# A change to a kernel

A Trainium2 kernel in raw Bass. Each change is traced through the code before it is run; then its result is given, and at the end why.

## The inputs

From the reference program:

~~~python
kernel_name = 'mk_decoder_preln_d2_seqx_r8_9c5384'
~~~

The reference program's inputs, by name, type and shape:

~~~text
x: float32 [16, 56, 256]
ctx_1024: float32 [16, 1500, 128]
L0_attn_Wq: float32 [256, 256]
L0_attn_bq: float32 [256]
L0_attn_Wk: float32 [256, 256]
L0_attn_bk: float32 [256]
L0_attn_Wv: float32 [256, 256]
L0_attn_bv: float32 [256]
L0_attn_Wo: float32 [256, 256]
L0_attn_bo: float32 [256]
L0_attn_alibi_slopes: float32 [16]
L0_xattn_Wq: float32 [256, 2048]
L0_xattn_Wk: float32 [128, 2048]
L0_xattn_Wv: float32 [128, 2048]
L0_xattn_Wo: float32 [2048, 256]
L0_xattn_gq: float32 [128]
L0_xattn_gk: float32 [128]
L0_ffn_factors: float32 [8, 256, 256]
L0_ffn_bias: float32 [256]
L1_attn_W_Q: float32 [256, 256]
L1_attn_W_K: float32 [128, 256]
L1_attn_W_V: float32 [128, 256]
L1_attn_W_O: float32 [256, 256]
L1_xattn_Wq: float32 [256, 256]
L1_xattn_bq: float32 [256]
L1_xattn_Wk: float32 [128, 256]
L1_xattn_bk: float32 [256]
L1_xattn_Wv: float32 [128, 256]
L1_xattn_bv: float32 [256]
L1_xattn_Wkv_dca: float32 [128, 512]
L1_xattn_bkv_dca: float32 [512]
L1_xattn_qn_w: float32 [16]
L1_xattn_qn_b: float32 [16]
L1_xattn_kn_w: float32 [16]
L1_xattn_kn_b: float32 [16]
L1_xattn_kn_dca_w: float32 [16]
L1_xattn_kn_dca_b: float32 [16]
L1_xattn_Wo: float32 [256, 256]
L1_xattn_bo: float32 [256]
L1_ffn_gate_w: float32 [16, 256]
L1_ffn_w1: float32 [16, 64, 256]
L1_ffn_w2: float32 [16, 256, 64]
L1_ffn_w3: float32 [16, 64, 256]
L1_ffn_ws_gate: float32 [256, 256]
L1_ffn_ws_up: float32 [256, 256]
L1_ffn_ws_down: float32 [256, 256]
L1_ffn_shared_gate_w: float32 [1, 256]
~~~

## The kernel

This version passes the check below. Parts that the changes do not touch are left out, as marked.

~~~python
from contextlib import ExitStack
import numpy as np
import concourse.bass as bass
from concourse import mybir
from concourse.alu_op_type import AluOpType as ALU
ACT = mybir.ActivationFunctionType
AX = mybir.AxisListType
F32 = mybir.dt.float32
F32R = mybir.dt.float32r
U32 = mybir.dt.uint32
P = 128
B, S, D = 16, 56, 256
R = 2 * S
NT = B // 2
G = 2
SL = 64
H, HD = 16, 16
HM = 8
KC = D // P
W = HM * S
C = 1500
CD = 128
CR = 125
CT = C // CR
NDCA = 16
# ... lines 26 to 29 left out
CHUNK = 3
# ... lines 31 to 36 left out
RING, GROUP = 16, 4
SPLIT, KEY = 3, 6
# ... lines 39 to 41 left out
LAST = SUMS_AT + 3
NARROW = range(3, 8)
Q_BANKS, K_BANKS = (1, 5), (2, 0)
# ... lines 45 to 51 stand in the diff
QW = 4 * S
class Step:
    def __init__(self, sem, n=1):
        self.sem, self.n = sem, n
    def credit(self, eng):
        eng.sem_inc(self.sem, CREDIT * self.n)
    def done(self, index):
# ... lines 59 to 64 stand in the diff
    return CR if layer == 0 else min(CR, C - NDCA - t * CR)
def at_first(b):
    return isinstance(b, int) and b == 0
# ... lines 68 to 72 left out
def batch_at(first, u, lag):
    at = tile_at(first, u, lag)
    return at[0] if at and at[1] == 0 else None
# ... lines 76 to 82 left out
class Buffers:
    def __init__(self, T, PT, va, Km, qT, Z, mx, rc, cx, cT):
        self.T, self.PT, self.va, self.Km, self.qT = T, PT, va, Km, qT
        self.Z, self.mx, self.rc, self.cx, self.cT = Z, mx, rc, cx, cT
def build(nc, a, out):
    ctx = ExitStack()
    with ctx:
# ... lines 90 to 94 left out
        def step(name, n=1):
            s = Step(sem(name), n)
            by_engine[name.split("_")[0]].append(s)
            return s
        PS = ctx.enter_context(nc.psum_tensor("PS", [P, 8, 512], F32))
        x = sb("x", [P, NT, D])
        ident = sb("ident", [P, P])
# ... lines 102 to 115 left out
        keyT = sb("keyT", [P, 3, KC, CR])
# ... lines 117 to 137 left out
        def region(start, size):
            used[start] = 0
            def take(*shape):
                n = int(np.prod(shape))
                at = start + used[start]
# ... lines 143 to 184 left out
        wo_x1 = take(KC, D)
# ... lines 186 to 202 left out
        DCA = Buffers(NDCA, pT_dca, dca_values, take(G, 2, KC, HM * NDCA), take(G, KC, S + SL),
# ... lines 204 to 233 left out
        cxT = take(C)
        cxn = take(CT, CD)
        take = region(M0 + 4 * H * S, KC * D)
        un = take(QW)
# ... lines 238 to 278 left out
        sp_vo, sp_xs = sem("sp_vo"), sem("sp_xs")
# ... lines 280 to 285 left out
        pool_init = sem("pool_init")
# ... lines 287 to 289 left out
        dve_x = step("dve_x")
# ... lines 291 to 304 left out
        pe_cT, act_cT = step("pe_cT"), step("act_cT")
# ... lines 306 to 310 left out
        sp_cxT = [step(f"sp_cxT{c}", 16) for c in range(CT // CHUNK)]
        sp_cxn = [step(f"sp_cxn{c}", 16) for c in range(CT // CHUNK)]
        act_whi, dve_wlo = sem("act_whi"), sem("dve_wlo")
        act_chi, dve_clo, act_qhi, dve_qlo = step("act_chi"), step("dve_clo"), step("act_qhi", 2), step("dve_qlo", 2)
# ... lines 315 to 327 left out
        act_q1, dve_q1m, dve_kmd = step("act_q1"), step("dve_q1m", 2), step("dve_kmd", 2)
        act_yh, pe_vd, dve_vd = sem("act_yh"), sem("pe_vd"), sem("dve_vd")
# ... lines 330 to 341 left out
        def loop(eng, start, end):
            return nc.Fori(start, end, 1, engines=bass.OrderedEngineSet([eng.engine]), hint_back_edge=True)
        block = ctx.enter_context(nc.Block())
        @block.sync
        def _(sp):
# ... lines 347 to 349 left out
            for dst, name in ((ident, "ident"), (wq0, "wq0"), (wk0, "wk0"), (wv0, "wv0"), (bqk0, "bqk0")):
# ... lines 351 to 359 left out
            def context(X):
                def part(b, c):
                    span = slice(c * CHUNK * CR, (c + 1) * CHUNK * CR)
                    sp.dma_start(cxT[:, span], a["ctxT"][b, :, span]).then_inc(sp_cxT[c].sem, 16)
                def part_rows(b, c):
                    span = slice(c * CHUNK * CR, (c + 1) * CHUNK * CR)
                    sp.dma_start(cxn[0:CR, c * CHUNK:(c + 1) * CHUNK, :],
                                 a["ctx"][b, span, :].rearrange("(t r) c -> r t c", r=CR)).then_inc(sp_cxn[c].sem, 16)
                def next_part(b, c):
                    wait(sp, act_chi, (X * B + b - 1) * (CT // CHUNK) + c)
                    wait(sp, dve_clo, (X * B + b - 1) * (CT // CHUNK) + c)
                    part(b, c)
                def next_rows(b, c):
                    wait(sp, pe_pv, (X * B + b - 1) * CT + CHUNK * c + CHUNK - 1)
                    part_rows(b, c)
                def parts(b, rows):
                    for c in range(CT // CHUNK):
# ... lines 377 to 385 stand in the diff
                parts(1, False)
                with loop(sp, 2, B - 1) as b:
                    parts(b, True)
                if X == 0:
                    for c in range(CT // CHUNK):
                        next_rows(B - 2, c)
                    for c in range(CT // CHUNK - 1):
                        next_rows(B - 1, c)
                    sp.wait_ge(sp_vo, 16)
                    for n in range(RING - CT):
                        last = (B - 1) * CT - (RING - CT) + n
                        if n == RING - CT - 1:
                            next_rows(B - 1, CT // CHUNK - 1)
                        wait(sp, pe_pv, last)
                        wait(sp, dve_sum, last)
                        at = slice(n * 2 * W, (n + 1) * 2 * W)
                        sp.dma_start(v_flat[:, at], vo_out[:, at]).then_inc(sp_vo, 16)
# ... lines 403 to 408 left out
            for dst, name in ((wq_x1, "wq_x1"), (wkv_d, "wkv_d"), (wo_x1, "wo_x1"), (ydT, "ydT"),
# ... lines 410 to 414 left out
                sp.dma_start(dst, a[name]).then_inc(sp_w1, 16)
            wait(sp, pe_y, NT + 2 * ROWS_AT[3] + 1)
            sp.dma_start(wop_a, a["wop_x1"][:, 0:3]).then_inc(sp_wop, 16)
# ... lines 418 to 423 stand in the diff
            sp.wait_ge(sp_xs, 16)
            wait(sp, pe_pv, (2 * B - 1) * CT - 1)
            sp.dma_start(x[0:R, :, :].rearrange("p j d -> p (j d)"), x_out).then_inc(sp_xs, 16)
# ... lines 427 to 429 left out
            for j in range(1, NT, G):
                wait(sp, dve_x, 6 * NT + j)
# ... lines 432 to 434 left out
        def _(pe):
            for s in by_engine["pe"]:
                s.credit(pe)
            def norm_T(js, L, bank=0):
                for g, j in enumerate(js):
                    wait(pe, dve_xn, L + j)
                    wait(pe, act_xT, L + j - 1)
                    for k in range(KC):
                        ins = pe.transpose(PS[:, bank, k * R:(k + 1) * R], xn[0:R, g, k * P:(k + 1) * P],
                                           ident[0:R, 0:R])
                    ins.then_inc(pe_xT.sem, 1)
            def project(left, right, row, bank, ready=None, first=0):
                y = PS[0:R, bank, first:first + D]
                if row is not None:
                    at = slice(32 * row, 32 * row + 1)
                    pe.matmul(y, ones[at, 0:R], rows[at, :], start=True, stop=False)
                if ready is not None:
                    wait(pe, *ready)
                for n, (le, ri) in enumerate(zip(left, right)):
                    ins = pe.matmul(y, le, ri, start=(row is None and n == 0), stop=(n == len(left) - 1))
                ins.then_inc(pe_y.sem, 1)
            def self_scores(js, U, J, ready):
                for g, j in enumerate(js):
                    for s, n in ready:
                        wait(pe, s, n + j)
                    wait(pe, act_cT, U + j - G)
                    wait(pe, dve_x, J + j - G)
# ... lines 462 to 477 left out
            def self_probabilities_T(js, U, ready):
                for g, j in enumerate(js):
                    wait(pe, *ready(j))
                    for n in range(2):
                        for p in range(4):
                            h = 2 * (4 * n + p)
                            ins = pe.transpose(PS[:, S_BANKS[g][n], p * P:(p + 1) * P],
                                               SA.Z[:, g, h:h + 2, :].rearrange("p h t -> p (h t)"), ident[:, :])
# ... lines 486 to 496 left out
            def context_out(js, U, V, wout, row):
# ... lines 498 to 502 left out
                for g, j in enumerate(js):
                    project([V.cT[:, g, k] for k in range(KC)], [wout[:, k, :] for k in range(KC)], row, S_BANKS[g][0],
                            ready=(act_cT, U + j))
            pe.wait_ge(sp_w0, 16 * 16)
            pe.wait_ge(pool_init, 7)
# ... lines 508 to 551 left out
            def context_part(X, b, t):
                if t % CHUNK == 0:
                    wait(pe, act_chi, (X * B + b) * (CT // CHUNK) + t // CHUNK)
                    wait(pe, dve_clo, (X * B + b) * (CT // CHUNK) + t // CHUNK)
            def tile_of(t, n_rows):
                return [c[:, t * CR:t * CR + n_rows] for c in (c_hi, c_lo)]
# ... lines 558 to 562 left out
            def keys(b, t, half):
                context_part(0, b, t)
                for n in (0, 1) if half == 0 else (2, 3):
# ... lines 566 to 573 left out
                    three_passes(PS[0:CR, key_bank(t, n), :], tile_of(t, CR), [w[:, n * 512:(n + 1) * 512] for w in (w_hi, w_lo)])\
                        .then_inc(pe_kp.sem, 1)
            def scores(b, t, k):
                K = b * CT + t
                wait(pe, dve_t, K - 1)
                for m in range(2):
                    if t == 0:
                        pe.wait_ge(dve_qlo.sem, dve_qlo.done(b) - 1 + m)
                    ins = three_passes(PS[0:CR, 2 + m, 0:W], tile_of(t, CR), (q_hi[:, m, :], q_lo[:, m, :]))
                ins.then_inc(pe_sx.sem, 1)
            def keys_1(b, t):
# ... lines 585 to 588 left out
                bank = t % 2
                three_passes(PS[0:n_rows, bank, :], tile_of(t, n_rows), (w_hi[:, 0:2 * D], w_lo[:, 0:2 * D]))
                pe.matmul(PS[0:n_rows, bank, 0:D], b_sel[:, 0:n_rows], b_rows, start=False, stop=True, skip_group_check=True)\
                    .then_inc(pe_k1.sem, 1)
            def keys_1T(b, t):
# ... lines 594 to 596 left out
                for m in range(KC):
                    ins = pe.transpose(PS[:, 5, m * CR:m * CR + n_rows],
                                       centred(t)[0:n_rows, m * P:(m + 1) * P], ident[0:n_rows, 0:n_rows])
                ins.then_inc(pe_k1T.sem, 1)
            def scores_1(b, t):
# ... lines 602 to 607 stand in the diff
                ins.then_inc(pe_sx.sem, 1)
            def weighted_values(b, t, k):
                K = (B + b) * CT + t
                p, odd = score_tile(1, k), k // CT % 2
# ... lines 612 to 617 stand in the diff
                    for j in range(4):
                        h = 4 * r + j
                        ins = pe.matmul(PS[32 * j:32 * j + HV, 4, r * S:(r + 1) * S], value_tile(odd, t)[0:n_rows, h, :],
# ... lines 621 to 623 left out
            def sums_to_heads(b):
# ... lines 625 to 627 left out
                pe.matmul(PS[:, 6, 0:QW], zsel[:, :], un, start=True, stop=True).then_inc(pe_zs.sem, 1)
            def weighted_context(b, t, k):
                if t % CHUNK == 0:
                    wait(pe, sp_cxn[t // CHUNK], b)
# ... lines 632 to 635 left out
                for m in range(2):
                    ins = pe.matmul(PS[:, 4 + m, 0:W], cxn[0:CR, t, :], p[0:CR, m * W:(m + 1) * W],
                                    start=(t == 0), stop=(t == CT - 1))
                ins.then_inc(pe_pv.sem, 1)
            def maxima_T(X, b):
# ... lines 641 to 646 left out
                for q in range(7):
                    ins = pe.transpose(PS[:, 6 + q // 4, (q % 4) * CR:(q % 4 + 1) * CR], Mx[0:CR, q * P:(q + 1) * P],
                                       ident[0:CR, 0:CR])
                ins.then_inc(pe_mT.sem, 1)
            def to_all_partitions(col, done):
                for m, chunks in enumerate((range(0, 4), range(4, 7))):
                    if col is mcol:
# ... lines 654 to 656 left out
                    for q in chunks:
                        ins = pe.matmul(PS[:, 6 + m, q % 4 * P:(q % 4 + 1) * P], col[:, q:q + 1].broadcast_to([P, P]), ident[:, :],
                                        start=True, stop=True, skip_group_check=True)
                    ins.then_inc(done[0].sem, 1)
            def sum_columns(b):
# ... lines 662 to 664 left out
                for q in range(7):
                    ins = pe.matmul(PS[:, 7, 4 * CR + q:4 * CR + q + 1], Zs[0:CR, q * P:(q + 1) * P], ones[0:CR, 0:1],
                                    start=True, stop=True, skip_group_check=True)
                ins.then_inc(pe_zc.sem, 1)
            def output_rows(j):
# ... lines 670 to 673 left out
                if s:
                    wait(pe, dve_x, NT + 2 * ROWS_AT[s - 1] + g)
                ot = OTe[j // 3] if j < 4 else OTs[:, g]
                project([ot[:, h, :] for h in range(H)], [vo[:, h, :] for h in range(H)], None, 2 + g)
            def cross_attention(X):
                def slot(first, u):
                    key, score, value = (tile_at(first, u, lag) for lag in (KEY, SCORE, PV))
                    turn, spread, summed, shared = (batch_at(first, u, lag) for lag in (TURN, TURN + 1, SUMS_AT, SUMS_AT + 1))
                    if key and X == 0:
                        keys(key[0], key[1], 0)
                    elif key:
                        keys_1(key[0], key[1])
                    if value:
                        (weighted_context, weighted_values)[X](*value)
                    if X == 1 and tile_at(first, u, KEY + 2):
                        keys_1T(*tile_at(first, u, KEY + 2)[:2])
                    if X == 1 and turn is not None:
                        maxima_T(1, turn)
                    if spread is not None:
                        to_all_partitions(mcol, (pe_mb, X * B + spread))
                    if X == 0 and summed is not None:
                        sum_columns(summed)
                    if X == 0 and shared is not None:
                        to_all_partitions(zcol, (pe_zb, shared))
                    if key and X == 0:
                        keys(key[0], key[1], 1)
                    if score and X == 0:
                        scores(*score)
                    elif score:
                        scores_1(*score[:2])
                    if X == 0 and turn is not None:
                        maxima_T(0, turn)
                    if X == 1 and shared is not None:
                        sums_to_heads(shared)
                    if X == 0 and isinstance(first, int) and first == B and u in EARLY:
                        if EARLY[u] == 0:
                            pe.wait_ge(sp_vo, 16 + 16 * (RING - CT))
# ... lines 711 to 719 stand in the diff
            wait(pe, dve_x, NT - 1)
            value_output(P, wvT_x0, wo_x0, 0)
            pe.wait_ge(dve_setup, 2)
# ... lines 723 to 731 left out
            def query_T(k4):
# ... lines 733 to 735 left out
                for h in range(4):
                    ins = pe.transpose(PS[:, 5 + n % 2, h * R:(h + 1) * R], qn_a[0:R, 4 * n + h, :], ident[0:R, 0:R])
# ... lines 738 to 746 left out
            def next_norm_T(j):
                wait(pe, dve_xn, NT + j)
                wait(pe, act_xT, NT + j - 1)
                for k in range(KC):
                    ins = pe.transpose(PS[:, 0, k * R:(k + 1) * R], xn[0:R, j % G, k * P:(k + 1) * P], ident[0:R, 0:R])
# ... lines 752 to 764 left out
            def mixed(s):
                for g, j in enumerate((G * s, G * s + 1)):
                    wait(pe, act_xT, 2 * NT + (2 if s == 3 else 0) + j)
                    if s:
                        wait(pe, dve_x, NT + 2 * MIX_AT[s - 1] + g)
                    project([xT_mix[:, g, k] for k in range(KC)], [fmix[:, k, :] for k in range(KC)], 1, (4, 7)[g])
            def dca_value_heads(n):
# ... lines 772 to 776 left out
                ins.then_inc(pe_vd, 1)
# ... lines 778 to 818 left out
            for n in range(2):
# ... lines 820 to 822 left out
                for m in range(KC):
                    ins = pe.transpose(PS[:, 1, m * P:(m + 1) * P], kd[:, n, m * P:(m + 1) * P], ident[:, :])
# ... lines 825 to 828 left out
            wait(pe, dve_x, NT + 2 * ROWS_AT[3] + 1)
            front_1((0, 1), True)
            norm_T((6, 7), 2 * NT + 2, bank=3)
            mixed(3)
            wait(pe, dve_x, 3 * NT - 1)
# ... lines 834 to 841 left out
            def dca_queries_T(js):
                for g, j in enumerate(js):
                    wait(pe, dve_q1n, j)
                    for k in range(KC):
                        ins = pe.transpose(PS[:, Q_BANKS[g], k * R:(k + 1) * R], qs[0:R, g, k * P:(k + 1) * P], ident[0:R, 0:R])
# ... lines 847 to 863 left out
            with loop(pe, 0, NT // G - 1) as i:
                tiles(i, True)
            tiles(NT // G - 1, False)
            def dca_scores(js):
                for g, j in enumerate(js):
                    wait(pe, act_q1, j)
                    wait(pe, dve_kmd, j)
                    wait(pe, dve_x, 4 * NT + (j if j < G else j - 2 * G) - G)
                    for b in range(2):
                        for m in range(KC):
                            at = m * HM * NDCA
                            ins = pe.matmul(PS[SL * b:SL * b + SL, S_BANKS[g][0], at:at + HM * NDCA],
                                            DCA.qT[:, g, m, S * b:S * b + SL], DCA.Km[:, g, b, m], start=True, stop=True,
                                            skip_group_check=True)
# ... lines 878 to 885 stand in the diff
                    wait(pe, act_cT, 2 * NT + j - G)
                    for m in range(KC):
                        ins = pe.transpose(PS[:, S_BANKS[g][1], m * P:(m + 1) * P], DCA.Z[:, g, m * P:(m + 1) * P], ident[:, :])
                    ins.then_inc(pe_pTd.sem, 1)
            def dca_weighted(js):
                for g, j in enumerate(js):
                    wait(pe, act_pTd, j)
                    for b in range(2):
                        for m in range(KC):
                            ins = pe.matmul(PS[SL * b:SL * b + SL, S_BANKS[g][0], m * HM * HV:(m + 1) * HM * HV],
                                            DCA.PT[:, g, m, SL * b:SL * b + SL], DCA.va[:, 2 * j + b, m, :],
                                            start=True, stop=True, skip_group_check=True)
                    ins.then_inc(pe_o.sem, 1)
            def dca_context_T(js):
                for g, j in enumerate(js):
                    wait(pe, dve_cx, 2 * NT + j)
                    for k in range(KC):
                        ins = pe.transpose(PS[:, S_BANKS[g][1], k * P:(k + 1) * P], DCA.cx[:, g, k * P:(k + 1) * P], ident[:, :])
                    ins.then_inc(pe_cT.sem, 1)
            for i in range(NT // G):
                js, after = pair(i), pair(i + 1)
                if after:
                    dca_queries(after)
# ... lines 909 to 912 left out
                if pair(i + 2):
                    if i > 0:
                        wait(pe, dve_x, 4 * NT + js[0] - 1)
                    norm_T(pair(i + 2), 4 * NT)
                dca_weighted(js)
                dca_context_T(js)
# ... lines 919 to 930 stand in the diff
                wait(pe, dve_ot, B + 2 * j + 1)
                wait(pe, dve_x, 5 * NT + j - 2)
                project([Qall[:, 2 * j, 0, r * R:(r + 1) * R] for r in range(4)], wop_x1, None, 2 + j % 2)
            pe.wait_ge(sp_moe, 3 * 16)
            wait(pe, dve_x, 6 * NT - 1)
            def expert_norm_T(j):
                wait(pe, dve_xn, 5 * NT + j)
                wait(pe, act_xT, 5 * NT + j - 1)
                wait(pe, dve_x, 6 * NT + j - 3)
                for k in range(KC):
                    ins = pe.transpose(PS[:, 0, k * R:(k + 1) * R], xn[0:R, j % G, k * P:(k + 1) * P], ident[0:R, 0:R])
# ... lines 942 to 957 left out
            def hidden_T(j):
                wait(pe, dve_h, j)
                for n in range(3):
                    if n == 0:
                        wait(pe, act_xT, 5 * NT + min(j + 2, NT - 1))
                        wait(pe, dve_x, 6 * NT + j - 1)
# ... lines 964 to 967 left out
                    for c in range(4 * n, min(4 * n + 4, FA // P)):
                        ins = pe.transpose(PS[:, 7 if n == 1 else 0, (c % 4) * R:(c % 4 + 1) * R],
                                           hm[0:R, j % G, c * P:(c + 1) * P], ident[0:R, 0:R])
                    ins.then_inc(pe_hT.sem, 1)
            def experts_out(j):
                wait(pe, act_hT, j)
                project([hT[:, j % G, c] for c in range(FA // P)], [w2[:, c, :] for c in range(FA // P)], None, 0)
# ... lines 975 to 986 left out
        def _(act):
            for s in by_engine["act"]:
                s.credit(act)
            def norm_T(js, L, to=xT, bank=0):
# ... lines 991 to 994 left out
            def self_values(js, U, pairs):
                for g, j in enumerate(js):
                    wait(act, pe_v, U + j)
                    for e in range(2):
                        at = slice(SL * e, SL * e + S)
# ... lines 1000 to 1016 left out
            def context_out(js, U, V, bias):
                for g, j in enumerate(js):
# ... lines 1019 to 1021 left out
                    if bias is not None:
                        act.activation(to[:, 0], c[:, 0], ACT.Identity, bias=bias[:, 0:1])
                        act.activation(to[:, 1], c[:, 1], ACT.Identity, bias=bias[:, 1:2]).then_inc(act_cT.sem, 1)
                    else:
                        act.copy(to, c).then_inc(act_cT.sem, 1)
            act.wait_ge(pool_init, 7)
# ... lines 1028 to 1033 left out
            def tiles(i, more):
                js = [i * G + g for g in range(G)]
                after = [j + G for j in js]
                self_values(js, 0, PAIRS)
                if more:
                    norm_T(after, 0)
# ... lines 1040 to 1042 left out
                if more:
                    queries_0(after)
# ... lines 1045 to 1048 left out
            with loop(act, 0, NT // G - 1) as i:
# ... lines 1050 to 1056 left out
            def squares(b, t, half):
                K = b * CT + t
                for n in (0, 1) if half == 0 else (2, 3):
                    wait(act, pe_kp, K * 4 + n)
                    if n in SUMMED[t]:
                        i = sum(SUMS[:t]) + SUMMED[t].index(n)
                        wait(act, dve_ss, b * sum(SUMS) + i - 2)
                        act.activation(sqr[0:CR, i % 2, :], PS[0:CR, key_bank(t, n), :], ACT.Square).then_inc(act_sq.sem, 1)
                    else:
                        wait(act, pool_vek, K - 2)
                        done = b * sum(ACC) + sum(ACC[:t]) + 4 * (n // 2)
                        for h in range(4):
                            wait(act, act_scrap, done + h - 2)
                            act.activation(scrap[h % 2][0:CR, :], PS[0:CR, key_bank(t, n), h * XD:(h + 1) * XD], ACT.Square,
                                           accum_out=ssr[0:CR, t % 2, 4 * n + h:4 * n + h + 1]).then_inc(act_scrap.sem, 1)
            def key_squares_1(b, t, odd):
                n_rows = rows_in(1, t)
                bank = t % 2
                wait(act, pe_k1, b * CT + t)
                wait(act, dve_k1ss, b * CT + t - 1)
                act.activation(squared[0:n_rows, :, 0:HD], PS[0:n_rows, bank, 0:D].rearrange("p (h d) -> p h d", h=H),
                               ACT.Square, scale=HD ** -0.5).then_inc(act_k1s.sem, 1)
                wait(act, pe_k1T, b * CT + t - 3)
                act.copy(centred(t)[0:n_rows, :], PS[0:n_rows, bank, 0:D]).then_inc(act_k1c.sem, 1)
                wait(act, pe_pv, (B + b - 2) * CT + t)
                act.copy(value_tile(odd, t)[0:n_rows, :, 1:HV],
                         PS[0:n_rows, bank, D:2 * D].rearrange("p (h d) -> p h d", h=H)).then_inc(act_v.sem, 1)
            def keys_T(b, t):
                n_rows = rows_in(1, t)
                wait(act, pe_k1T, b * CT + t)
                wait(act, pe_sx, B * CT + b * CT + t - 3)
                act.activation(keyT[:, t % 3, :, 0:n_rows], PS[:, 5, 0:KC * CR].rearrange("p (m r) -> p m r", m=KC)[:, :, 0:n_rows],
                               ACT.Identity, scale=lncol[:, 2:3], bias=lncol[:, 3:4]).then_inc(act_k1T.sem, 1)
# ... lines 1090 to 1095 stand in the diff
                   .then_inc(act_t.sem, 1)
            def split_context(X, b, c):
                span = slice(c * CHUNK * CR, (c + 1) * CHUNK * CR)
                wait(act, sp_cxT[c], X * B + b)
                last = (b - 1) * CT + CHUNK * c + CHUNK - 1
                if X == 0 and not at_first(b):
                    wait(act, pe_sx, last)
                elif X == 1 and not at_first(b):
                    wait(act, pe_k1, last)
                act.copy(c_hi[:, span], cxT[:, span]).then_inc(act_chi.sem, 1)
            def split_queries(b):
                if not at_first(b):
# ... lines 1108 to 1118 left out
            def keep_maxima(X, b):
                u = X * B + b
                if X == 0 and not at_first(b):
                    wait(act, pool_d, u * CT - 1)
                if X == 1 or not at_first(b):
                    wait(act, dve_d, u * CT - 1)
                for m, n in enumerate((512, 2 * W - 512)):
                    act.wait_ge(pe_mb.sem, pe_mb.done(u) - 1 + m)
                    act.copy(Mb[0:CR, m * 512:m * 512 + n], PS[0:CR, 6 + m, 0:n]).then_inc(act_mb.sem, 1)
# ... lines 1128 to 1131 left out
            def keep_outputs(X, b):
# ... lines 1133 to 1136 left out
                else:
                    wait(act, dve_ot, B + b - 1)
                    act.copy(un, PS[:, 4, 0:QW]).then_inc(act_un.sem, 1)
            def stage_early(j):
                if j == 0:
                    wait(act, dve_ss, B * sum(SUMS) - 1)
                    wait(act, dve_clo, B * (CT // CHUNK) - 1)
# ... lines 1144 to 1151 left out
            def cross_attention(X):
                def slot(first, u):
                    key, less, value = (tile_at(first, u, lag) for lag in (KEY, EXP, PV))
                    spread, shared, queries = (batch_at(first, u, lag) for lag in (TURN + 1, SUMS_AT + 1, SCORE))
                    if X == 0 and queries is not None:
                        split_queries(queries)
                    if key and X == 0:
                        squares(key[0], key[1], 0)
                    elif key:
                        key_squares_1(key[0], key[1], key[2] // CT % 2)
                    if spread is not None:
                        keep_maxima(X, spread)
                    if less and X == 0 and less[1] == 0:
                        probabilities(X, *less)
                    if key and X == 0:
                        squares(key[0], key[1], 1)
# ... lines 1168 to 1175 stand in the diff
                        probabilities(X, *less)
                    if X == 1 and tile_at(first, u, SCORE):
                        keep_scores(*tile_at(first, u, SCORE))
                    if value and value[1] == CT - 1:
                        keep_outputs(X, value[0])
                    if X == 0 and isinstance(first, int) and first == B and u + 2 in EARLY:
                        stage_early(EARLY[u + 2])
                for u in range(GROUP * CT):
                    slot(0, u)
                with loop(act, 1, B // GROUP) as i:
                    for u in range(GROUP * CT):
                        slot(i * GROUP, u)
                for u in range(LAST):
                    slot(B, u)
# ... lines 1190 to 1248 left out
            norm_T((6, 7), 2 * NT + 2, to=xT_mix, bank=3)
            act.wait_ge(pool_init, 13)
# ... lines 1251 to 1254 left out
            def dca_queries_T(js):
                for g, j in enumerate(js):
                    wait(act, pe_q1T, j)
                    wait(act, dve_q1m, j - G)
                    act.activation(DCA.qT[:, g, :, 0:R], PS[:, Q_BANKS[g], 0:KC * R].rearrange("p (m r) -> p m r", m=KC),
# ... lines 1260 to 1276 left out
            with loop(act, 0, NT // G - 1) as i:
                tiles(i, True)
            tiles(NT // G - 1, False)
            for i in range(NT // G):
# ... lines 1281 to 1286 stand in the diff
                for g, j in enumerate(js):
                    wait(act, pe_pTd, j)
                    act.copy(DCA.PT[:, g], PS[:, S_BANKS[g][1], 0:KC * P].rearrange("p (m q) -> p m q", m=KC))\
                       .then_inc(act_pTd.sem, 1)
                if pair(i + 2):
                    norm_T(pair(i + 2), 4 * NT)
# ... lines 1293 to 1300 stand in the diff
                act.copy(xT[:, j % G], PS[:, 0, 0:KC * R].rearrange("p (k r) -> p k r", k=KC)).then_inc(act_xT.sem, 1)
            def hidden_T(j):
                for n in range(3):
                    act.wait_ge(pe_hT.sem, pe_hT.done(j) - 2 + n)
# ... lines 1305 to 1322 left out
        def _(dve):
            for s in by_engine["dve"]:
                s.credit(dve)
            def norm_stats(js, L, J):
                for g, j in enumerate(js):
                    if J > 0:
                        wait(dve, dve_x, J - NT + j)
# ... lines 1330 to 1345 left out
            def less_largest(js, U, V, banks, largest, z):
                for g, j in enumerate(js):
                    s = banks(g).rearrange("p m (h t) -> p m h t", h=HM)
# ... lines 1349 to 1371 left out
            def add_rows(js, J, banks=(2, 2), first=(0, 0)):
                for g, j in enumerate(js):
                    wait(dve, pe_y, J + j)
                    dve.tensor_tensor(x[0:R, j, :], x[0:R, j, :], PS[0:R, banks[g], first[g]:first[g] + D], ALU.add)\
                       .then_inc(dve_x.sem, 1)
            dve.wait_ge(sp_w0, 16 * 16)
            dve.wait_ge(sp_x, 16)
            dve.wait_ge(pool_init, 7)
# ... lines 1380 to 1392 left out
            def tiles(i, more):
                js = [i * G + g for g in range(G)]
                after = [j + G for j in js]
# ... lines 1396 to 1427 left out
            def scores(b, t, k):
# ... lines 1429 to 1434 left out
                dve.tensor_tensor(score_tile(0, k)[0:CR].rearrange("p (m h s) -> p m h s", m=2, h=HM),
                                  PS[0:CR, 2:4, 0:W].rearrange("p m (h s) -> p m h s", h=HM),
                                  by_head(rkr[0:CR, t % 6, :]), ALU.mult).then_inc(dve_t.sem, 1)
            def running_maximum(X, b, t, k):
# ... lines 1439 to 1445 left out
                if t == 0:
                    wait(dve, pe_mT, X * B + b - 1)
                    dve.tensor_copy(Mx[0:CR, :], s).then_inc(dve_mxr.sem, 1)
# ... lines 1449 to 1451 left out
            def sum_probabilities(b, t, k):
# ... lines 1453 to 1455 left out
                if t == 0:
                    wait(dve, pe_zc, b - 1)
                    dve.tensor_copy(Zs[0:CR, :], p).then_inc(dve_sum.sem, 1)
                else:
                    wait(dve, dve_sum, K - 1)
                    dve.tensor_tensor(Zs[0:CR, :], Zs[0:CR, :], p, ALU.add).then_inc(dve_sum.sem, 1)
# ... lines 1462 to 1470 left out
            def reciprocal_sums(u):
                wait(dve, pe_zc, u)
                dve.reciprocal(zcol[:, 0:7], PS[:, 7, 4 * CR:4 * CR + 7]).then_inc(dve_zcol.sem, 1)
            def outputs_1(b, odd):
                wait(dve, pe_zs, b)
                dve.reciprocal(rzb, PS[:, 6, 0:QW]).then_inc(dve_zr.sem, 1)
# ... lines 1477 to 1479 left out
                dve.tensor_tensor(o, un.rearrange("p (r s) -> p r s", r=4), rzb.rearrange("p (r s) -> p r s", r=4), ALU.mult)\
# ... lines 1481 to 1486 left out
            def split_context(X, b, c):
                span = slice(c * CHUNK * CR, (c + 1) * CHUNK * CR)
                wait(dve, act_chi, (X * B + b) * (CT // CHUNK) + c)
                dve.tensor_tensor(c_lo[:, span], cxT[:, span], c_hi[:, span].bitcast(F32), ALU.subtract)\
                   .then_inc(dve_clo.sem, 1)
# ... lines 1492 to 1515 left out
            def row_added(j):
                s = j // G
                wait(dve, pe_y, NT + 2 * (ROWS_AT[s] - s) + j)
                dve.tensor_tensor(x[0:R, j, :], x[0:R, j, :], PS[0:R, 2 + j % G, 0:D], ALU.add).then_inc(dve_x.sem, 1)
            def cross_attention(X):
                def slot(first, u):
                    key, score, less, value = (tile_at(first, u, lag) for lag in (KEY, SCORE, LESS, PV))
                    turn, summed, done, queries = (batch_at(first, u, lag) for lag in (TURN, SUMS_AT, SUMS_AT + 2, SCORE))
                    if X == 0 and queries is not None:
                        split_queries(queries)
                    if key and X == 0:
                        key_norms(key[0], key[1])
                    if X == 1 and tile_at(first, u, KEY + 2):
                        normal_keys(*tile_at(first, u, KEY + 2)[:2])
                    if key and X == 1:
                        key_sums(key[0], key[1])
                    if X == 1 and turn is not None:
                        maxima(B + turn)
# ... lines 1534 to 1541 stand in the diff
                        sum_probabilities(*value)
                    if X == 0 and score:
                        scores(*score)
                    if X == 0 and turn is not None:
                        maxima(turn)
                    if X == 0 and score:
                        running_maximum(X, *score)
                    if X == 1:
                        ahead = tile_at(first, u, SCORE + 1)
                        if ahead and ahead[1] < CT - 1:
                            running_maximum(X, *ahead)
                        if score and score[1] == CT - 1:
                            running_maximum(X, *score)
                    if X == 0 and isinstance(first, int) and first == B and u - 2 in EARLY:
                        row_added(EARLY[u - 2])
                    if done is not None and X == 0:
                        outputs(X, done)
                    elif done is not None:
                        outputs_1(done, (u - SUMS_AT - 2) // CT % 2)
                for u in range(GROUP * CT):
                    slot(0, u)
                with loop(dve, 1, B // GROUP) as i:
                    for u in range(GROUP * CT):
                        slot(i * GROUP, u)
                for u in range(LAST):
                    slot(B, u)
# ... lines 1568 to 1617 left out
            def centre(v, n, at):
                v = v.rearrange("p (n d) -> p n d", d=HD)
                dve.wait_ge(dve_setup, at)
                dve.tensor_reduce(mean[:, 0:n], v, AX.X, ALU.add).then_inc(dve_setup, 1)
                dve.wait_ge(dve_setup, at + 1)
                dve.tensor_scalar(mean[:, 0:n], mean[:, 0:n], 1.0 / HD, None, ALU.mult).then_inc(dve_setup, 1)
                dve.wait_ge(dve_setup, at + 2)
                dve.tensor_tensor(v, v, mean[:, 0:n].unsqueeze(2).broadcast_to([P, n, HD]), ALU.subtract)\
                   .then_inc(dve_setup, 1)
            def dca_value_heads(n):
                dve.wait_ge(pe_vd, n + 1)
# ... lines 1629 to 1678 left out
            dve.wait_ge(pool_init, 13)
# ... lines 1680 to 1712 left out
            def dca_masked_keys(js):
                for g, j in enumerate(js):
                    for b in range(2):
                        dve.tensor_tensor(DCA.Km[:, g, b].rearrange("p m (h t) -> p m h t", h=HM),
# ... lines 1717 to 1720 left out
            def tiles(i, more):
                js = [i * G + g for g in range(G)]
                after = [j + G for j in js]
                if more:
                    wait(dve, dve_x, 3 * NT - 1)
                    norm(after, 3 * NT, 0)
# ... lines 1727 to 1729 left out
                if more:
                    rotate(after)
# ... lines 1732 to 1743 left out
                add_rows(js, 3 * NT, banks=(3, 6))
            with loop(dve, 0, NT // G - 1) as i:
                tiles(i, True)
            tiles(NT // G - 1, False)
            def dca_less_largest(g, j):
                s = PS[:, S_BANKS[g][0], 0:H * NDCA].rearrange("p (m h t) -> p m h t", m=KC, h=HM)
                wait(dve, pe_s, 2 * NT + j)
                top_of = DCA.mx[:, g, :].rearrange("p (m h) -> p m h", m=KC)
                dve.tensor_reduce(top_of, s, AX.X, ALU.max).then_inc(dve_mx.sem, 1)
                wait(dve, dve_mx, NT + j)
                dve.tensor_tensor(DCA.Z[:, g, :].rearrange("p (m h t) -> p m h t", m=KC, h=HM), s,
                                  top_of.unsqueeze(3).broadcast_to([P, KC, HM, NDCA]), ALU.subtract).then_inc(dve_z.sem, 1)
            def dca_masked_queries(g, j):
                wait(dve, act_q1, j)
                for m in range(KC):
                    dve.tensor_tensor(Qall[:, 2 * j:2 * j + 2, m].rearrange("p b (h s) -> p b h s", h=HM),
                                      DCA.qT[:, g, m, 0:R].rearrange("p (b s) -> p b s", b=2).unsqueeze(2)
                                      .broadcast_to([P, 2, HM, S]),
# ... lines 1762 to 1768 stand in the diff
                    norm_stats(next_but_one, 4 * NT, 4 * NT)
                if after:
                    dca_query_bias(after)
                if next_but_one:
                    norm_rows(next_but_one, 4 * NT)
                for g, j in enumerate(js):
                    if after:
                        dca_query_sum(g, after[g])
                    dca_less_largest(g, j)
                dca_masked_queries(0, js[0])
                if i > 0:
                    dca_add_rows(pair(i - 1))
                dca_masked_queries(1, js[1])
# ... lines 1782 to 1787 stand in the diff
            dca_add_rows(js)
            dve.wait_ge(pool_init, 14)
            cross_attention(1)
            dve.wait_ge(sp_xs, 32)
            with loop(dve, 0, NT // G) as i:
                add_rows([i * G + g for g in range(G)], 5 * NT, banks=(2, 3))
            def expert_norm(j):
                g = j % G
                wait(dve, dve_x, 5 * NT + j)
# ... lines 1797 to 1849 left out
            def expert_added(j):
                wait(dve, pe_y, 6 * NT + j)
                dve.tensor_tensor(x[0:R, j, :], x[0:R, j, :], PS[0:R, 0, 0:D], ALU.add).then_inc(dve_x.sem, 1)
# ... lines 1853 to 1863 left out
        def _(pool):
            for s in by_engine["pool"]:
                s.credit(pool)
            pool.memset(nhalf[:, :], -0.5).then_inc(pool_init, 1)
            pool.memset(ones[:, :], 1.0).then_inc(pool_init, 1)
            def clear_self(count):
                pool.memset(SA.qT, 0.0).then_inc(pool_init, 1)
                pool.memset(SA.va, 0.0).then_inc(pool_init, 1)
                pool.memset(SA.Z[:, :, :, S:SL], 0.0).then_inc(pool_init, 1)
                pool.wait_ge(pool_init, count)
                pool.memset(SA.va[0:SL, :, :, :, HD:HV], 1.0).then_inc(pool_init, 1)
                pool.wait_ge(pool_init, count + 1)
                pool.memset(SA.va[SL:P, :, :, :, HV + HD:2 * HV], 1.0).then_inc(pool_init, 1)
                pool.wait_ge(pool_init, count + 2)
# ... lines 1878 to 1900 left out
            def less_maximum(b, t, k):
# ... lines 1902 to 1907 left out
                pool.tensor_tensor(s, s, Mb[0:CR, DIFF[0]:], ALU.subtract).then_inc(pool_d.sem, 1)
# ... lines 1909 to 1915 left out
            def cross_attention(X):
                def slot(first, u):
                    key, less = tile_at(first, u, KEY), tile_at(first, u, LESS)
                    if X == 1 and key:
                        key_norms_1(key[0], key[1])
                    if X == 0 and less and not (isinstance(less[0], int) and less[0] == B - 1):
                        less_maximum(*less)
                    if X == 0 and key:
                        key_norms(key[0], key[1])
# ... lines 1925 to 1946 left out
            def queries(i, more):
                js = [i * G + g for g in range(G)]
                for u in range(4 * G):
# ... lines 1950 to 1952 left out
                    heads = slice(4 * n, 4 * n + 4)
# ... lines 1954 to 1960 left out
            with loop(pool, 0, NT // G - 1) as i:
# ... lines 1962 to 1982 left out
            pool.memset(DCA.qT, 0.0).then_inc(pool_init, 1)
            norm((6, 7), 2 * NT + 2, 1e-5)
            with loop(pool, 1, NT // G) as i:
# ... lines 1986 to 1992 left out
            for i in range(NT // G):
                if pair(i + 1):
                    norm(pair(i + 1), 4 * NT, 1e-5)
# ... lines 1996 to 2005 stand in the diff
            cross_attention(1)
            with loop(pool, 0, NT // G) as i:
                norm([i * G + g for g in range(G)], 5 * NT, 1e-5)
def layout(v):
# ... lines 2010 to 2014 left out
    out = {
# ... lines 2016 to 2026 left out
        "ctx": f["ctx_1024"], "ctxT": f["ctx_1024"].transpose(0, 2, 1),
# ... lines 2028 to 2032 left out
    out.update(
# ... lines 2034 to 2040 left out
        wo_x1=chunks(f["L1_xattn_Wo"]),
# ... lines 2042 to 2066 left out
    out.update(
        ident=np.eye(P, dtype=np.float32),
# ... lines 2069 to 2088 left out
~~~

## The check

Each version is built for the chip and then run in the instruction-level simulator with its race detector on. The run must end, and the outputs must be finite and agree with the reference within bounds. A version can fail by a data race, a semaphore race, a deadlock, NaN or inf, wrong values, a read of memory that it has not written, or a refusal by the build. The simulator fills memory that was never written with NaN and refuses most reads of bytes that still belong to an earlier tile.

## Change 1, to the kernel above

~~~diff
--- before.py
+++ after.py
@@ -45,7 +45,7 @@
 S_BANKS = ((3, 4), (6, 7))
 PAIRS = H // 2
 ROWS_AT, MIX_AT = (0, 1, 3, 5), (2, 4, 6, 7)
-DCA_ROWS = ((2, 0), (0, D))
+DCA_ROWS, DCA_LAST_ROWS = ((2, 0), (0, D)), ((2, 0), (7, 0))
 EARLY = {14: 0, 18: 1, 21: 2}
 DIFF = (4 * S, W * 2)
 HV = HD + 1
@@ -59,6 +59,8 @@
         return (index + 1 + CREDIT) * self.n
 def wait(eng, step, index):
     eng.wait_ge(step.sem, step.done(index))
+def dca_rows_at(g, j):
+    return (DCA_ROWS if j < NT - G else DCA_LAST_ROWS)[g]
 def pair(i):
     return range(i * G, (i + 1) * G) if i < NT // G else None
 def rows_in(layer, t):
@@ -377,9 +379,9 @@
                         next_part(b + 1, c)
                         if rows and X == 0:
                             next_rows(b - 1, c)
-                for c in range(CT // CHUNK):
-                    part(0, c)
                 if X == 0:
+                    for c in range(CT // CHUNK):
+                        part(0, c)
                     for c in range(CT // CHUNK):
                         part_rows(0, c)
                 parts(0, False)
@@ -418,6 +420,12 @@
             sp.wait_ge(act_whi, 4)
             sp.wait_ge(dve_wlo, 2)
             sp.dma_start(wop_x1[3], a["wop_x1"][:, 3]).then_inc(sp_wop, 16)
+            sp.wait_ge(pe_vd, 8)
+            for c in range(CT // CHUNK):
+                wait(sp, act_chi, (B - 1) * (CT // CHUNK) + c)
+                wait(sp, dve_clo, (B - 1) * (CT // CHUNK) + c)
+                span = slice(c * CHUNK * CR, (c + 1) * CHUNK * CR)
+                sp.dma_start(cxT[:, span], a["ctxT"][0, :, span]).then_inc(sp_cxT[c].sem, 16)
             wait(sp, dve_x, 5 * NT - 1)
             sp.dma_start(x_out, x[0:R, :, :].rearrange("p j d -> p (j d)")).then_inc(sp_xs, 16)
             context(1)
@@ -602,6 +610,9 @@
                 n_rows = rows_in(1, t)
                 wait(pe, act_k1T, b * CT + t)
                 wait(pe, act_t, b * CT + t - 1)
+                if at_first(b) and t == 0:
+                    wait(pe, dve_q1m, NT - 1)
+                    wait(pe, dve_x, 5 * NT - 1)
                 for m in range(2):
                     ins = pe.matmul(PS[0:n_rows, 2 + m, 0:W], keyT[:, t % 3, m, 0:n_rows], Qall[:, b, m, :],
                                     start=True, stop=True)
@@ -612,6 +623,9 @@
                 n_rows = rows_in(1, t)
                 if t == 0:
                     wait(pe, act_un, B + b - 1)
+                if at_first(b) and t == 0:
+                    pe.wait_ge(pool_init, 19)
+                    pe.matmul(PS[:, 4, 0:QW], ident[:, :], un, start=True, stop=True)
                 wait(pe, act_v, b * CT + t)
                 wait(pe, act_p, K)
                 for r in range(4):
@@ -711,9 +725,13 @@
                         output_rows(EARLY[u])
                 for u in range(GROUP * CT):
                     slot(0, u)
-                with loop(pe, 1, B // GROUP) as i:
-                    for u in range(GROUP * CT):
-                        slot(i * GROUP, u)
+                if X == 0:
+                    with loop(pe, 1, B // GROUP) as i:
+                        for u in range(GROUP * CT):
+                            slot(i * GROUP, u)
+                else:
+                    for u in range(GROUP * CT, B * CT):
+                        slot(0, u)
                 for u in range(LAST):
                     slot(B, u)
             pe.wait_ge(sp_wx0, 8 * 16)
@@ -878,8 +896,9 @@
                     ins.then_inc(pe_s.sem, 1)
             def dca_rows(js):
                 for g, j in enumerate(js):
-                    project([DCA.cT[:, g, k] for k in range(KC)], [wo_x1[:, k, :] for k in range(KC)], 2, DCA_ROWS[g][0],
-                            ready=(act_cT, 2 * NT + j), first=DCA_ROWS[g][1])
+                    bank, first = dca_rows_at(g, j)
+                    project([DCA.cT[:, g, k] for k in range(KC)], [wo_x1[:, k, :] for k in range(KC)], 2, bank,
+                            ready=(act_cT, 2 * NT + j), first=first)
             def dca_probabilities_T(js):
                 for g, j in enumerate(js):
                     wait(pe, act_e, 2 * NT + j)
@@ -919,12 +938,8 @@
                 if after:
                     dca_queries_T(after)
             dca_rows(js)
-            wait(pe, dve_q1m, NT - 1)
             pe.wait_ge(dve_wlo, 3)
             pe.wait_ge(act_whi, 6)
-            wait(pe, dve_x, 5 * NT - 1)
-            pe.wait_ge(pool_init, 19)
-            pe.matmul(PS[:, 4, 0:QW], ident[:, :], un, start=True, stop=True)
             cross_attention(1)
             pe.wait_ge(sp_wop, 2 * 16)
             for j in range(NT):
@@ -1090,6 +1105,8 @@
             def keep_scores(b, t, k):
                 n_rows = rows_in(1, t)
                 K = B * CT + b * CT + t
+                if at_first(b) and t == 0:
+                    act.wait_ge(sp_xs, 16)
                 wait(act, pe_sx, K)
                 wait(act, pe_pv, K - RING)
                 act.copy(score_tile(1, k)[0:n_rows].rearrange("p (m w) -> p m w", m=2), PS[0:n_rows, 2:4, 0:W])\
@@ -1168,8 +1185,9 @@
                     if X == 0 and shared is not None:
                         keep_sums(shared)
                     for c in range(CT // CHUNK):
-                        if batch_at(first, u, SPLIT * c) is not None:
-                            split_context(X, batch_at(first, u, SPLIT * c), c)
+                        split = batch_at(first, u, SPLIT * c)
+                        if split is not None and not (X == 1 and c == 0 and at_first(split)):
+                            split_context(X, split, c)
                     if X == 1 and tile_at(first, u, KEY + 2):
                         keys_T(*tile_at(first, u, KEY + 2)[:2])
                     if less and (X == 1 or less[1]):
@@ -1281,6 +1299,8 @@
                 js, after = pair(i), pair(i + 1)
                 if after:
                     dca_query_squares(after)
+                else:
+                    split_context(1, 0, 0)
                 for g, j in enumerate(js):
                     wait(act, dve_z, 2 * NT + j)
                     act.activation(DCA.Z[:, g, :], DCA.Z[:, g, :], ACT.Exp, scale=HD ** -0.5).then_inc(act_e.sem, 1)
@@ -1293,8 +1313,6 @@
                 context_out(js, 2 * NT, DCA, bvcol)
                 if after:
                     dca_queries_T(after)
-            wait(act, dve_x, 5 * NT - 1)
-            act.wait_ge(sp_xs, 16)
             cross_attention(1)
             def expert_norm_T(j):
                 wait(act, pe_xT, 5 * NT + j)
@@ -1534,8 +1552,9 @@
                     if X == 0 and summed is not None:
                         reciprocal_sums(summed)
                     for c in range(CT // CHUNK):
-                        if batch_at(first, u, SPLIT * c + 1) is not None:
-                            split_context(X, batch_at(first, u, SPLIT * c + 1), c)
+                        split = batch_at(first, u, SPLIT * c + 1)
+                        if split is not None and not (X == 1 and c == 0 and at_first(split)):
+                            split_context(X, split, c)
                     if less:
                         less_maximum(X, *less)
                     if X == 0 and value:
@@ -1762,7 +1781,8 @@
                                       hmask[:, :].unsqueeze(1).unsqueeze(3).broadcast_to([P, 2, HM, S]), ALU.mult)\
                        .then_inc(dve_q1m.sem, 1)
             def dca_add_rows(js):
-                add_rows(js, 4 * NT, banks=[bank for bank, _ in DCA_ROWS], first=[first for _, first in DCA_ROWS])
+                at = [dca_rows_at(g, j) for g, j in enumerate(js)]
+                add_rows(js, 4 * NT, banks=[bank for bank, _ in at], first=[first for _, first in at])
             for i in range(NT // G):
                 js, after, next_but_one = pair(i), pair(i + 1), pair(i + 2)
                 if next_but_one:
@@ -1782,6 +1802,8 @@
                 if after:
                     dca_masked_keys(after)
                     dca_normal_query(0, after[0])
+                if not after:
+                    split_context(1, 0, 0)
                 normal_context(js, 2 * NT, DCA)
                 if after:
                     dca_normal_query(1, after[1])
@@ -1996,10 +2018,10 @@
                 for g, j in enumerate(pair(i)):
                     wait(pool, dve_q1ss, j)
                     rsqrt_rows(rs1a[0:R, g, :], ss1a[0:R, g, :], R, H, pool_q1v, pool_q1r, j)
-            wait(pool, dve_x, 5 * NT - 1)
             pool.memset(squared[:, :, HD:HV], 1e-6).then_inc(pool_init, 1)
             pool.memset(un, 0.0).then_inc(pool_init, 1)
             pool.memset(v_even[:, :, :, 0:1], 1.0).then_inc(pool_init, 1)
+            wait(pool, dve_x, 5 * NT - 1)
             pool.memset(v_last[:, :, :, 0:1], 1.0).then_inc(pool_init, 1)
             for part in values_at:
                 pool.memset(part[:, :, :, 0:1], 1.0).then_inc(pool_init, 1)
~~~

### Trace

1. The hunks, in the diff's order.
 - Constants: `DCA_LAST_ROWS = ((2, 0), (7, 0))` is new, and `dca_rows_at(g, j)` picks it for j >= NT - G = 6.
 - SP: `part(0, c)` of `context(1)` moves ahead of the x_out store, behind `pe_vd` 8, `act_chi` and `dve_clo`; it writes cxT and raises `sp_cxT[c]`.
 - PE: `scores_1` takes over the `dve_q1m` and `dve_x` waits; `weighted_values` takes over `pool_init` 19 and the zeroing matmul into bank 4; the layer 1 loop is unrolled; `dca_rows` uses the new banks; the old waits go.
 - ACT: `keep_scores` takes `sp_xs` 16; `split_context(1, 0, 0)` moves into the last DCA pair; the `dve_x` and `sp_xs` waits before `cross_attention(1)` go.
 - DVE: `split_context(1, 0, 0)` moves likewise; `dca_add_rows` uses the new banks.
 - Pool: three memsets (squared, un, v_even) move ahead of `wait(pool, dve_x, 5 * NT - 1)`.

2. SP loads. B = 16 and CT // CHUNK = 4. The old `next_part` index for X = 1, b = 0 would be (16 + 0 - 1)*4 + c = 60 + c; the new code waits for (B - 1)*4 + c, also 60 + c. So both readers of the layer 0 chunk are finished before cxT is overwritten. The number of increments on `sp_cxT[c]` is unchanged, because `context` now skips them for X = 1. What else shares cxT's bytes between the two attentions sits in omitted lines; `pe_vd` 8 appears to cover it, and no fault is claimed there.

3. Split order. ACT's `split_context(1, 0, 0)` waits for `sp_cxT[0]` index 16, which the new SP load raises without needing `dve_x` 5*NT - 1. DVE's split waits for `act_chi` index 64, raised by ACT at the start of its last pair. Could this deadlock? SP's earlier waits (`act_whi` 4, `dve_wlo` 2, `pe_vd` 8) belong to the work before DCA as far as the printed lines show, and nothing printed makes them depend on the last pair. In the slots the test `X == 1 and c == 0 and at_first(split)` skips exactly that one split, so counts stay in step. `at_first` needs an int b: slot(0, u) gives one, and the looped batches are never 0.

4. Pool memsets. The order of the seven increments is kept, so `pool_init` 14 still means that squared is cleared, and 19 means all. PE waits for 19 before reading un. Whether the bytes of un and v_even are still live for DCA depends on region lines that are left out.

5. PE's waits. Removed before `cross_attention(1)`: `dve_q1m` NT - 1, `dve_x` 5*NT - 1 and `pool_init` 19. The first reader of Qall and first writer of banks 2 and 3 is `scores_1` at b = 0, t = 0, which has the first two. The first use of un and bank 4 is `weighted_values`, which has the third. `keys_1` now starts early in banks 0 and 1. Does DVE still read bank 0 columns 256 to 511 for j = 5? DVE runs `dca_add_rows(pair(2))` before `normal_context` of pair 3, and PE waits for `dve_cx` 2*NT + 7 in `dca_context_T`, so that read is over. This is evidently why the last pair leaves bank 0.

6. Unrolled slots. GROUP*CT = 48 and B*CT = 192, so u runs 48 to 191 with first = 0, the same tiles as i = 1 to 3 did. ACT and DVE keep loops, but the per-tile increments are the same.

7. The new bank, 7, for j = 7. `S_BANKS = ((3, 4), (6, 7))`, so for g = 1 `S_BANKS[g][1]` is 7. Who uses bank 7 just before? `dca_context_T` on the last pair writes `PS[:, S_BANKS[g][1], k * P:(k + 1) * P]` for k = 0, 1, which for j = 7 is bank 7, columns 0 to 255, all 128 partitions, and increments `pe_cT`. ACT's `context_out(js, 2 * NT, DCA, bvcol)` then moves it into DCA.cT with two activations on `c[:, 0]` and `c[:, 1]` and increments `act_cT`. The line defining c is omitted, but DCA.cT must come from this transpose and the printed lines give it no other place in PSUM.

8. Does `ready=(act_cT, 2 * NT + j)` protect that read? In `project`, the order is
 `if row is not None:` ... `pe.matmul(y, ones[at, 0:R], rows[at, :], start=True, stop=False)`
 and only afterwards `if ready is not None: wait(pe, *ready)`. `dca_rows` passes row 2, so the row matmul goes out before the wait.

9. By hand, for js = (6, 7). g = 0: row matmul into bank 2, wait for `act_cT` index 2*8 + 6 = 22, two matmuls, increment `pe_y`. g = 1: row matmul into `PS[0:112, 7, 0:256]`, with no wait since index 22; then wait for index 23, two matmuls. Index 22 is raised by ACT's second activation for j = 6. ACT's two activations for j = 7, reading bank 7 columns 0 to 255, come after it. Nothing orders them before PE's row matmul.

10. Could another wait close it? Between `dca_context_T(js)` and the final `dca_rows(js)` stands only `if after: dca_queries_T(after)`, and for i = 3 `after` is None. The old banks escaped: for j = 7 the row matmul went to bank 0, not a transpose bank, and the self-attention `context_out` projects into `S_BANKS[g][0]` (3 and 6), not the transposed banks. So the hoisted row matmul was harmless until now.

11. Consequence. PE overwrites partitions 0 to 111 of the transposed context with the bias row, or does so while ACT reads. The Trainium skill's PSUM page says that a TensorE write and a ScalarE access in the same bank and quadrant at once raise an error and are not arbitrated, and that guarding must be by bank. If PE wins, DCA.cT for j = 7 gets the bias row, finite but wrong.

12. The remaining places. `dca_add_rows` reads bank 7 columns 0 to 255 after `pe_y`, matching the writer. Later bank 7 use, `maxima_T` of batch 0, comes well after `scores_1`'s `dve_x` wait. ACT's `keep_scores` has `sp_xs` 16 before the first score tile is written; value_tile for batch 0 appears to be v_even.

13. Forecast. The unordered write and read of bank 7 exists on every schedule, and the race detector should report it before any comparison of values. Overlaps in omitted region lines are only possible faults. The expected result is a data race between PE's row matmul for j = 7 and ACT's read of the transposed context; wrong values would come second.

Verdict before the run: it fails with a data race (chance of passing: 4 in 100).

### Result

The version failed with a data race.

~~~text
PsumBankConflict: PSUM bank conflict (core 0): PE WRITE(PS) and the earlier Activation READ(PS) both use PSUM bank 7, partitions 0-31, and nothing orders them: the earlier instruction is Activation instruction #2393 and engine PE is only synchronized with Activation instructions through #2391.
Prior Instruction I-17659 : ACT Activation out=[dt.float32@big_set+32720:[[33244, 128], [1, 112]]] in=[dt.float32@PS_set+3712:[[4096, 128], [64, 2], [1, 56]], dt.float32@bvcol_set+1:[[4, 128], [1, 1]], 1, 0] func=ActivationFunctionType.Identity  update:S[act_cT]++1
Current Instruction I-5709 :  PE Matmult out=[dt.float32@PS_set+3584:[[4096, 112], [1, 256]]] in=[dt.float32@rows_set+16384:[[256, 1], [1, 256]], dt.float32@ones_set+8192:[[128, 1], [1, 112]]] start_tensor_calc=True stop_tensor_calc=False tile_size=(32, 128) tile_position=(64, 0) 
~~~

## Trying a fix

Steps 8 to 10 found this fault. PE I-5709 is the row matmul for j = 7 (bank 7, from 3584); Activation #2393 reads bank 7 from 3712, the k = 1 half. PE knows only #2391, `act_cT` index 22. A repair must place index 23 before that matmul.

~~~diff
--- before.py
+++ after.py
@@ -898,6 +898,7 @@
                 for g, j in enumerate(js):
                     bank, first = dca_rows_at(g, j)
+                    wait(pe, act_cT, 2 * NT + j)
                     project([DCA.cT[:, g, k] for k in range(KC)], [wo_x1[:, k, :] for k in range(KC)], 2, bank,
-                            ready=(act_cT, 2 * NT + j), first=first)
+                            first=first)
             def dca_probabilities_T(js):
                 for g, j in enumerate(js):
~~~

The same wait, with the same count, now stands ahead of the row matmul, so ACT has read bank 7 before PE writes it. ACT's copy for j never needs the rows of j, so no cycle arises, and no increment changes. The weight matmuls still follow the wait. The remaining risk is a second fault among the left-out region lines, above all the bytes of un, squared and v_even, which Pool now clears earlier. Chance of passing: 77 in 100.

The patched version passed the check.

The run confirms that waiting for `act_cT` ahead of the row matmul removes the conflict, and that the earlier memsets of un, squared and v_even bring no fault in the check; it was not run on a chip. The patch cures the fault and keeps bank 7. It orders more than needed: the wait stands before all eight row matmuls, though only j = 7 writes the bank just transposed, and the fault does not require it before the other seven. That a repair "must place index 23 before that matmul" holds only while the rows of j = 7 stay in bank 7.

## Why change 1 failed

The deciding rule is that a wait does not protect what its engine issues before it. In `project` the `ready` wait guards the operands of the later matmuls; the row matmul has already opened the bank by then.

The change set this off by choosing `(7, 0)` for j = 7. Before it, that matmul went to bank 0, into which `dca_context_T` does not transpose.

A run on a chip could go wrong: the Trainium skill's PSUM page says that a TensorE write and a ScalarE read of one bank and quadrant at once raise an error, and that the read mostly gets wrong data. An early write would also replace the context on partitions 0 to 111 (not run).

The trace in hindsight. Step 8 decided it; steps 7, 9 and 10 matched it to bank 7 and found no other wait.

Step 4 miscounts in "the order of the seven increments is kept". The order is kept, but by its own reading 14 is `squared` and 19 is all, which makes six; the length of `values_at` is not printed.

Step 10 is wrong to call bank 0 "not a transpose bank": `norm_T(pair(i + 2), 4 * NT)` transposes into it by default. The old row matmul escaped because the context transposes of the last pair are not in bank 0. Its words on banks 3 and 6, "not the transposed banks", can hold only for the context transposes of self-attention, whose lines are left out: `self_probabilities_T` transposes into both banks of `S_BANKS[g]`.

Step 9 gives ACT's reads as columns 0 to 255. The message shows that the second activation reads two runs of 56 columns, from columns 128 and 192.

Step 11 overstates the guard: the Trainium skill's PSUM page asks for it by bank and quadrant, and gives the bank alone as the simple form.

Steps 2, 4 and 12 leaned on left-out lines (bytes shared with cxT, un and v_even, `value_tile`). The hunks they describe, and those behind the deadlock doubt of step 3, stand unchanged in the patched version, so the check found no fault in them there.

To carry over. When a result moves to another PSUM bank, find the first instruction that writes that bank, which may come before the helper's wait (here the row matmul in `project`), and check that every earlier access by another engine to the same bank and quadrants is ordered before it.
